# A change to a kernel

A Trainium2 kernel in raw Bass. Each change is traced through the code before it is run; then its result is given, and at the end why.

## The inputs

From the reference program:

~~~python
kernel_name = 'mk_decoder_postln_d1_seqx_r8_bb0b5a'
~~~

The reference program's inputs, by name, type and shape:

~~~text
x: float32 [16, 128, 128]
ctx_1024: float32 [16, 128, 128]
L0_attn_Wq: float32 [128, 128]
L0_attn_bq: float32 [128]
L0_attn_Wk: float32 [128, 128]
L0_attn_bk: float32 [128]
L0_attn_Wv: float32 [128, 128]
L0_attn_bv: float32 [128]
L0_attn_Wo: float32 [128, 128]
L0_attn_bo: float32 [128]
L0_attn_Weq: float32 [128, 128]
L0_attn_beq: float32 [128]
L0_attn_Wek: float32 [128, 128]
L0_attn_bek: float32 [128]
L0_attn_amp_w: float32 [16, 128]
L0_attn_amp_b: float32 [16]
L0_attn_ph_w: float32 [16, 128]
L0_attn_ph_b: float32 [16]
L0_attn_mix_w: float32 [16, 8, 8]
L0_attn_mix_b: float32 [16, 8]
L0_attn_ln_g: float32 [128]
L0_attn_ln_b: float32 [128]
L0_xattn_Wq: float32 [128, 128]
L0_xattn_bq: float32 [128]
L0_xattn_Wk: float32 [128, 128]
L0_xattn_bk: float32 [128]
L0_xattn_Wv: float32 [128, 128]
L0_xattn_bv: float32 [128]
L0_xattn_Wo: float32 [128, 128]
L0_xattn_bo: float32 [128]
L0_ffn_gate_w: float32 [16, 128]
L0_ffn_w1: float32 [16, 128, 64]
L0_ffn_w3: float32 [16, 128, 64]
L0_ffn_w2: float32 [16, 64, 128]
~~~

## The kernel

This version passes the check below. Parts that the changes do not touch are left out, as marked.

~~~python
import math
from contextlib import ExitStack
import concourse.bass as bass
from concourse import mybir
F32 = mybir.dt.float32
BF16 = mybir.dt.bfloat16
U8 = mybir.dt.uint8
ACT = mybir.ActivationFunctionType
ALU = mybir.AluOpType
AX = mybir.AxisListType
NB = 16
S = 128
D = 128
H = 16
HD = D // H
NE = 16
INTER = 64
# ... lines 18 to 24 left out
NG = H // GH
Q_PART = (0, 0, 0, 1, 1, 2)
# ... lines 27 to 29 left out
KC = NE * INTER // 128
TC = 512
NCH = NB * S // TC
# ... lines 33 to 51 left out
def slot_batch(n):
    return Batch2(n // 4, n % 4)
# ... lines 54 to 56 left out
def build(nc, a, k, out):
    with ExitStack() as ctx:
        def sb(name, shape, dt=F32):
            return ctx.enter_context(nc.sbuf_tensor(name, shape, dt))
        def sem(name):
            return ctx.enter_context(nc.semaphore(name))
        ident = sb("ident", [128, 128])
        neg_ident = sb("neg_ident", [128, 128], BF16)
# ... lines 65 to 72 stand in the diff
        bias_perm = sb("bias_perm", [7, D])
        mix_n = sb("mix_n", [128, HD])
        mix_bd_n = sb("mix_bd_n", [128, H, HD])
        mix_bd = sb("mix_bd", [128, D])
        bv_cols = sb("bv_cols", [128, 128])
# ... lines 78 to 81 left out
        gate_t = sb("gate_t", [128, NE])
# ... lines 83 to 93 left out
        x_t = sb("x_t", [128, NB * S])
        c_t = sb("c_t", [128, NB * S])
# ... lines 96 to 105 left out
        w1 = sb("w1", [128, NE * INTER])
        w3 = sb("w3", [128, NE * INTER])
        w2 = sb("w2", [128, KC, D])
        pf = sb("pf", [128, 2, 2, S])
        rest = sb("rest", [128, 2, 2, S])
        parts = [sb(f"parts{p}", [128, 2, 3, 2, S], BF16) for p in range(2)]
        stk = [sb(f"stk{p}", [128, 2, H, 2, S], BF16) for p in range(2)]
        stk2 = [stk[k % 2][:].rearrange("p a h u t -> p a (h u t)")[:, :, k // 2 * H * S:k // 2 * H * S + H * S]
                .rearrange("p a (h t) -> p a h t", t=S) for k in range(4)]
        scr1 = nc.dram_tensor("parts1_dram", (NB, 2, 3, 128, 2, S), BF16, kind="Internal").ap()
        scr2 = nc.dram_tensor("parts2_dram", (NB, 2, 3, 128, S), BF16, kind="Internal").ap()
# ... lines 117 to 120 left out
        decayed_e = sb("decayed_e", [128, 2, GH, S])
        shift = sb("shift", [128, 2, GH], BF16)
        top = sb("top", [128, 2, H], BF16)
        top_t = sb("top_t", [128, 2, S], BF16)
        prob = [sb(f"prob{p}", [128, GH, S]) for p in range(2)]
        prob_t = [sb(f"prob_t{p}", [128, GH, S]) for p in range(2)]
        prob2 = prob + prob_t
        pvs = sb("pvs", [128, NG, S])
# ... lines 129 to 137 left out
        zero_col = sb("zero_col", [128, 1])
        stats = sb("stats", [128, 2, 6])
        mv = sb("mv", [128, 2, 2])
        veps = sb("veps", [128, 2])
        rstd = sb("rstd", [128, 2])
# ... lines 143 to 154 stand in the diff
        fveps = sb("fveps", [128, 4])
        frstd = sb("frstd", [128, 4])
        fout = sb("fout", [128, 4, D])
        x1 = x_tok
        x2 = c_tok
        bank = [ctx.enter_context(nc.psum_tensor(f"bank{i}", [128, 512], F32)) for i in range(8)]
# ... lines 161 to 170 left out
        in_ffn = sem("in_ffn")
# ... lines 172 to 177 left out
        stored = sem("stored")
        class Layer:
            def __init__(self, n, kinds, spills):
# ... lines 181 to 197 left out
                self.shifted = sem(f"shifted{n}")
# ... lines 199 to 204 left out
                self.pv_ev = sem(f"pv_ev{n}")
# ... lines 206 to 214 left out
        L1, L2 = Layer(1, slice(0, 2), 1), Layer(2, slice(0, 1), 1)
# ... lines 216 to 224 left out
        turn1 = sem("turn1")
        turn1_ev = sem("turn1_ev")
        x1_out = sem("x1_out")
        v2_mm = sem("v2_mm")
        v2_ready = sem("v2_ready")
# ... lines 230 to 236 stand in the diff
        route_t = sem("route_t")
        route_ev = sem("route_ev")
        gate_mm = sem("gate_mm")
# ... lines 240 to 246 stand in the diff
        inner_g = sem("inner_g")
        frs = sem("frs")
        FT = 10
# ... lines 250 to 259 stand in the diff
            sp.dma_start(ident[:], k["ident"]).then_inc(in_const, 16)
            def load_x(c, done):
                sp.dma_start(x_tok[:, 4 * c:4 * c + 4, :],
                             a["x"][4 * c:4 * c + 4].rearrange("b t d -> t b d")).then_inc(done, 16)
            names = ["L0_attn_Wq", "L0_attn_Weq", "L0_attn_Wk", "L0_attn_Wek", "L0_attn_Wv",
                     "L0_attn_Wo", "L0_xattn_Wq", "L0_xattn_Wk", "L0_xattn_Wv", "L0_xattn_Wo"]
            for i, n in enumerate(names):
                sp.dma_start(wn[:, i, :], a[n]).then_inc(in_qk if i < 4 else in_w, 16)
                if i == 3:
                    load_x(0, in_x0)
            for c in range(1, 4):
                load_x(c, in_x)
            for c in range(4):
# ... lines 273 to 279 stand in the diff
                             a["L0_ffn_w3"].rearrange("e h i -> h e i")).then_inc(in_ffn, 16)
                sp.dma_start(w2[:], a["L0_ffn_w2"].rearrange("(c e) i h -> (e i) c h", e=2)).then_inc(in_ffn, 16)
            def spill(L, b):
                sp.wait_ge(L.low, b.n + 1)
                if L is L1:
                    sp.dma_start(scr1[bass.ds(b.n, 1)].rearrange("b a c p u t -> p (b a c) u t"),
                                 parts[b.par][:].rearrange("p a c u t -> p (a c) u t")).then_inc(L.spilled[b.par], 16)
                else:
                    sp.dma_start(scr2[bass.ds(b.n, 1)].rearrange("b a c p t -> p (b a c) t"),
                                 parts[b.par][:, :, :, 0, :].rearrange("p a c t -> p (a c) t")
                                 ).then_inc(L.spilled[b.par], 16)
            def stack(L, b):
                sp.wait_ge(L.spilled[b.par], b.pair * L.spill_step + L.spill_step)
                if L is L1:
                    if not isinstance(b.n, int) or b.n >= 2:
                        sp.wait_ge(L.scores, NG * b.n - NG)
                    stacked = L.stacked[b.par]
                else:
                    if not isinstance(b.n, int) or b.n >= 4:
                        sp.wait_ge(L.shifted, NG * b.n - 3 * NG)
                    else:
                        sp.wait_ge(L1.scores, NG * NB - (NG if b.n == 0 else 0))
                    stacked = L.stacked[b.buf]
                if L is L1:
                    src = scr1[bass.ds(b.n, 1)].rearrange("b a c (f h) u t -> a (b c) f (h u t)", h=H)
                    dst = stk[b.par][:].rearrange("p a h u t -> p a (h u t)")
                else:
                    src = scr2[bass.ds(b.n, 1)].rearrange("b a c (f h) t -> a (b c) f (h t)", h=H)
                    dst = stk2[b.buf].rearrange("p a h t -> p a (h t)")
                n = HD
                for at, reps in ((0, 3), (3, 2), (5, 1)):
                    part = Q_PART[at]
                    for r in range(reps):
                        sp.dma_start(dst[(at + r) * n:(at + r + 1) * n, 0, :], src[0, part]
                                     ).then_inc(stacked, 16)
                    sp.dma_start(dst[at * n:(at + reps) * n, 1, :],
                                 src[1, 0:reps].rearrange("c r x -> (c r) x")
                                 ).then_inc(stacked, 16)
            def pair1(p):
                for par in range(2):
# ... lines 320 to 322 left out
                    if isinstance(p, int) and p == 0:
                        sp.wait_ge(zeroed[par], 1)
# ... lines 325 to 328 left out
            with sp.Fori(1, NB // 2 - 1) as p:
# ... lines 330 to 335 left out
                        spill(L2, b.back(-1))
                    stack(L2, b)
            spill(L2, Batch2(0, 0))
            quad2(0)
# ... lines 340 to 348 stand in the diff
            def rows(dst, src):
                n = src.shape[0]
                pool.dma_start(dst, src.unsqueeze(0).broadcast_to([128, n])).then_inc(in_rows, 16)
            for r, n in enumerate(("L0_attn_bq", "L0_attn_beq", "L0_attn_bk", "L0_attn_bek", "L0_xattn_bq",
                                   "L0_xattn_bk", "L0_attn_bv")):
                pool.dma_start(bias_rows[r:r + 1, :], a[n].unsqueeze(0)).then_inc(in_bias, 16)
# ... lines 355 to 363 left out
            pool.memset(stk[1][:].rearrange("p a h u t -> p (a h u t)").bitcast(F32), 0.0).then_inc(zeroed[1], 1)
# ... lines 365 to 369 left out
            def remainder(L, b):
# ... lines 371 to 373 left out
                pool.tensor_tensor(rest[:, :, L.kinds, :], pf[:, :, L.kinds, :], parts[b.par][:, :, 0, L.kinds, :],
                                   ALU.subtract).then_inc(L.rest, 1)
            def lowest(L, b):
                pool.wait_ge(L.mid, b.n + 1)
                with nc.allow_low_precision(reason="the third of three parts"):
                    pool.tensor_tensor(parts[b.par][:, :, 2, L.kinds, :], rest[:, :, L.kinds, :],
                                       parts[b.par][:, :, 1, L.kinds, :], ALU.subtract).then_inc(L.low, 1)
            def mix_values(b):
# ... lines 382 to 385 left out
                row = vsz[:, bass.ds(b.n, 1), :].rearrange("p b n -> p (b n)")
                val = row[:, 0:D]
                sup = row[:, D:2 * D].rearrange("p (h f) -> p h f", f=HD)
                c1 = coef[:, 0, bass.ds(b.n, 1), :].rearrange("p b h -> p (b h)").unsqueeze(2)
                c2 = coef[:, 1, bass.ds(b.n, 1), :].rearrange("p b h -> p (b h)").unsqueeze(2)
                ma = mixa[:].rearrange("p (h f) -> p h f", f=HD)
                mb = mixb[:].rearrange("p (h f) -> p h f", f=HD)
                pool.tensor_tensor(ma, sup, c1.broadcast_to([128, H, HD]), ALU.mult).then_inc(L1.v_step, 1)
                pool.tensor_tensor(mb[:, :, 1:HD], sup[:, :, 0:HD - 1], c2.broadcast_to([128, H, HD - 1]),
                                   ALU.mult).then_inc(L1.v_step, 1)
                pool.tensor_tensor(mb[:, :, 0:1], sup[:, :, HD - 1:HD], c2, ALU.mult).then_inc(L1.v_step, 1)
# ... lines 397 to 401 left out
            def inverse_root(b, which):
# ... lines 403 to 416 left out
                pool.tensor_tensor(neg_bias[:, c], neg_mean[:, c], rstd[:, c], ALU.mult).then_inc(root[which], 1)
            def gain_and_sum(b):
                pool.wait_ge(centre, b.n + 1)
                pool.tensor_tensor(gained[:], centred[:], ln_g[:], ALU.mult).then_inc(gain, 1)
# ... lines 421 to 425 left out
            def power(L, b, which, step, per, steps):
                pool.wait_ge(L.tail, b.n * steps + step)
# ... lines 428 to 454 left out
            pool.tensor_tensor(xb_all[:], x_tok[:], bo1[:].unsqueeze(1).broadcast_to([128, NB, D]),
                               ALU.add).then_inc(pool_set, 1)
            pool.tensor_tensor(xl_all[:], x_tok[:], ln_b[:].unsqueeze(1).broadcast_to([128, NB, D]),
# ... lines 458 to 461 left out
            with pool.Fori(3, 6) as p:
                pair1(p)
            pair1(6)
            def residual_bias(lo, hi):
                pool.wait_ge(x1_out, hi)
                pool.tensor_tensor(xb_all[:, lo:hi, :], x1[:, lo:hi, :],
                                   bo2[:].unsqueeze(1).broadcast_to([128, hi - lo, D]), ALU.add).then_inc(xb2, 1)
            def values2(b):
# ... lines 470 to 474 left out
                pool.tensor_copy(vmix[b.par][:, :, 0, :],
                                 v2_all[:, bass.ds(b.n, 1), :].rearrange("p b (h f) -> p (b h) f", f=HD)
                                 ).then_inc(L2.v_ready, 1)
            def slot2(b):
                if b.back(5).live:
                    power(L2, b.back(5), 0, 4, 1, TAIL2)
                if b.back(-3).live:
                    remainder(L2, b.back(-3))
                if b.back(1).live:
                    values2(b.back(1))
                if b.back(-3).live:
                    lowest(L2, b.back(-3))
# ... lines 487 to 498 left out
            slot2(slot_batch(0))
            slot1(9, 0)
            slot2(slot_batch(1))
            residual_bias(8, 12)
            slot1(9, 1)
            slot2(slot_batch(2))
            slot1(10, 0)
            slot2(slot_batch(3))
            residual_bias(12, NB)
            slot2(slot_batch(4))
            with pool.Fori(1, 3) as q:
                for i4 in range(1, 5):
# ... lines 511 to 519 stand in the diff
                if not isinstance(b.n, int) or b.n >= 1:
                    pe.wait_ge(L.proj_ev, b.n * 2)
                    if decayed:
                        pe.wait_ge(L.ent_ev, b.n * 2)
                    elif not isinstance(b.n, int) or b.n >= 5:
                        pe.wait_ge(L.top_t_ev, b.n - 4)
                xt = x_t[:, bass.ds(b.n * S, S)]
                if decayed:
                    for side in range(2):
                        for ent in range(2):
                            m = pe.matmul(bank[6][:, 256 * side + 128 * ent:256 * side + 128 * ent + 128],
                                          wqk1[:, side, ent, :, :].rearrange("p f h -> p (f h)"),
                                          xt, start=True, stop=True)
                else:
                    pe.matmul(bank[6][:, 0:128], xw_t[:, 0, :], xt, start=True, stop=True)
                    m = pe.matmul(bank[6][:, 128:256], xw_t[:, 1, :], c_t[:, bass.ds(b.n * S, S)],
                                  start=True, stop=True)
                m.then_inc(L.proj_done, 1)
            def score(b, g):
# ... lines 539 to 543 left out
                for j in range(GH):
                    m = pe.matmul(bank[g % 2][:, 128 * j:128 * j + 128], stk[b.par][:, 0, GH * g + j, 0, :],
                                  stk[b.par][:, 1, GH * g + j, 0, :], start=(j == 0), stop=True,
# ... lines 547 to 549 left out
                for j in range(GH):
                    m = pe.matmul(bank[2][:, 128 * j:128 * j + 128], stk[b.par][:, 0, GH * g + j, 1, :],
                                  stk[b.par][:, 1, GH * g + j, 1, :], start=True, stop=True)
                m.then_inc(L1.scores, 1)
            def subtract_max(b, g):
                u = b.n * NG + g
                pe.wait_ge(L1.maxed, u + 1)
                pe.matmul(bank[g % 2][:].rearrange("p (h t) -> p h t", h=GH), neg_ident[:],
                          shift[:, g % 2, :].unsqueeze(2).broadcast_to([128, GH, S]),
                          start=False, stop=True, skip_group_check=True).then_inc(L1.shifted, 1)
            def turn(b, g):
# ... lines 561 to 564 left out
                for j in range(GH):
                    t = pe.transpose(bank[3][:, 128 * j:128 * j + 128], prob[g % 2][:, j, :], ident[:])
# ... lines 567 to 587 left out
            def score_t(b, g):
# ... lines 589 to 602 left out
                m.then_inc(L2.shifted, 1)
            def weigh(L, b, g):
# ... lines 605 to 611 left out
                if g == 0:
                    pe.wait_ge(L.v_ready, b.n + 1)
                    if not isinstance(b.n, int) or b.n >= 2:
                        pe.wait_ge(L.pv_ev, b.n - 1)
# ... lines 616 to 620 left out
            def to_tokens(L, b, steps, read):
                pe.wait_ge(L.pv_ev, b.n + 1)
# ... lines 623 to 629 left out
            def turn_out(L, b):
                pe.wait_ge(L.normed, b.n + 1)
                pe.transpose(bank[7][:, 0:128], attn_o[:], ident[:]).then_inc(L.o_t, 1)
# ... lines 633 to 680 left out
            def slot2(bb):
                for g in range(NG):
                    unit2(bb, g)
# ... lines 684 to 688 left out
            pe.wait_ge(dve_set, DV_BIAS)
            pe.transpose(bank[3][:, 128:135], bias_perm[:], ident[0:7, 0:7])
            pe.transpose(bank[3][:, 135:142], bias_rows[:], ident[0:7, 0:7]).then_inc(pe_set, 1)
# ... lines 692 to 697 left out
            pe.wait_ge(dve_set, DV_QK)
# ... lines 699 to 707 left out
            pe.transpose(bank[2][:, 256:304], gates_n[:], ident[0:48, 0:48]).then_inc(pe_set, 1)
            project(L1, Batch(0, 1), True)
            pe.wait_ge(dve_set, DV_MIX)
            pe.transpose(bank[3][:, 0:128], mix_bd_n[:].rearrange("p h f -> p (h f)"), ident[:]).then_inc(pe_set, 1)
# ... lines 712 to 714 left out
            pe.wait_ge(dve_set, DV_SUP)
# ... lines 716 to 718 left out
            pe.wait_ge(dve_set, DV_WALL)
            pe.wait_ge(act_set, 4)
            for b in range(NB):
                if b >= 4:
                    pe.wait_ge(dve_set, DV_WALL + b - 3)
# ... lines 724 to 728 left out
            for c in range(4):
                pe.wait_ge(act_set, c + 2)
                for j in range(4):
                    t = pe.transpose(bank[C_BANK[c]][:, 128 * j:128 * j + 128], c_tok[:, 4 * c + j, :], ident[:])
# ... lines 733 to 735 left out
            def turn_chunk(x, c, to, done):
                for j in range(4):
                    t = pe.transpose(bank[to][:, 128 * j:128 * j + 128], x[:, 4 * c + j, :], ident[:])
                t.then_inc(done, 1)
# ... lines 740 to 766 left out
                turn_chunk(x1, c, 1, turn1)
            def logits(lo, hi, to):
                for b in range(lo, hi):
                    m = pe.matmul(bank[to][:, NE * (b - lo):NE * (b - lo) + NE], x_t[:, 128 * b:128 * b + 128],
# ... lines 771 to 781 stand in the diff
                    pe.wait_ge(L2.tail, 4 * TAIL2)
                    turn_chunk(x2, 0, 1, turn2)
                if n == 13:
                    pe.wait_ge(turn2_ev, 1)
# ... lines 786 to 794 left out
            with pe.Fori(2, 6) as p:
# ... lines 796 to 801 left out
            for n in range(NB + 1, NB + 3):
                for g in range(NG):
# ... lines 804 to 808 left out
                    unit2(slot_batch(n - NB - 1), g)
# ... lines 810 to 815 left out
            slot2(slot_batch(2))
            slot2(slot_batch(3))
            turn_x1(3)
            with pe.Fori(1, 3) as q:
                for i4 in range(4):
                    slot2(Batch2(q, i4))
            for n in range(12, NB + 3):
# ... lines 823 to 832 stand in the diff
                xt = x_t[:, bass.ds(c * TC, TC)]
                if late:
                    pe.wait_ge(silu, u - 1)
                pe.matmul(bank[kk % 2][:], w1[:, 128 * kk:128 * kk + 128], xt, start=True, stop=True
# ... lines 837 to 850 stand in the diff
                    m = pe.matmul(bank[6][:, 128 * t:128 * t + 128], actt[kk % 2][:, 128 * t:128 * t + 128],
                                  w2[:, kk, :], start=(kk == 0 and t == 0), stop=(kk == KC - 1),
                                  skip_group_check=True)
                m.then_inc(down, 1)
            def chunk(c):
                for kk in range(KC):
                    up(c, kk)
                    if kk >= 1:
                        down_product(c, kk - 1)
                    elif not isinstance(c, int) or c >= 1:
                        down_product(c - 1, KC - 1)
                    if isinstance(c, int):
                        route_second(c, kk)
            def route_second(c, kk):
                if (c, kk) == (0, 0):
                    slot2(slot_batch(NB + 3))
                if (c, kk) == (0, 2):
                    pe.wait_ge(L2.tail, NB * TAIL2)
                    turn_chunk(x2, 2, 7, turn2)
                if (c, kk) == (0, 3):
                    pe.wait_ge(turn2_ev, 3)
                    turn_chunk(x2, 3, 7, turn2)
# ... lines 873 to 883 stand in the diff
        @block.scalar
        def _(act):
            act.dma_start(decay[:], k["decay"]).then_inc(in_feat, 16)
            act.dma_start(mix_n[:], a["L0_attn_mix_w"].rearrange("h o d -> (h o) d")).then_inc(in_small, 16)
# ... lines 888 to 890 left out
            def take_projection(L, b, decayed):
# ... lines 892 to 895 left out
                at = 256 if decayed else 128
# ... lines 897 to 899 left out
                act.activation(pf[:, 1, 0, :], bank[6][:, at:at + 128], ACT.Identity,
                               bias=bias_t[:, col:col + 1]).then_inc(L.proj_ev, 1)
            def high(L, b, decayed):
# ... lines 903 to 907 left out
                act.copy(parts[b.par][:, :, 0, L.kinds, :], pf[:, :, L.kinds, :]).then_inc(L.high, 1)
            def middle(L, b):
                act.wait_ge(L.rest, b.n + 1)
                act.copy(parts[b.par][:, :, 1, L.kinds, :], rest[:, :, L.kinds, :]).then_inc(L.mid, 1)
            def exponent(L, b, g):
                u = b.n * NG + g
                act.wait_ge(L.shifted, u + 1)
# ... lines 915 to 918 left out
            def exponent2(b, g):
                u = b.n * NG + g
                act.wait_ge(L2.shifted, u + 1)
# ... lines 922 to 928 left out
            def take_top(b):
# ... lines 930 to 932 left out
                if not isinstance(b.n, int) or b.n >= 2:
                    act.wait_ge(L2.shifted, NG * b.n - NG)
                act.copy(top_t[0:H, b.par, :], bank[6][0:H, 256:256 + S // 2].bitcast(BF16)).then_inc(L2.top_t_ev, 1)
            def take_turned(L, b, g):
# ... lines 937 to 940 left out
                act.copy(prob_t[g % 2][:].rearrange("p h t -> p (h t)"), bank[3][:]).then_inc(L.turned_ev, 1)
            def take_pv(L, b):
# ... lines 943 to 947 left out
                act.copy(pvs[:].rearrange("p g t -> p (g t)"), bank[4 + b.par][:]).then_inc(L.pv_ev, 1)
            def take_out(L, b):
# ... lines 950 to 954 left out
                act.copy(attn_ot[:], bank[7][:, 0:128]).then_inc(L.o_t_ev, 1)
# ... lines 956 to 991 left out
            def unit2(bb, g):
# ... lines 993 to 998 left out
                if isinstance(bb.n, int) and (bb.n, g) == (15, 0):
                    route_exponent(0, NB // 2, 2)
# ... lines 1001 to 1008 left out
            def slot2(bb):
                for g in range(NG):
                    unit2(bb, g)
            def take_x(c):
                act.wait_ge(pe_set, PE_X[c])
                act.copy(x_t[:, 512 * c:512 * c + 512], bank[X_BANK[c]][:]).then_inc(act_set, 1)
            def take_c(c):
                act.wait_ge(pe_set, PE_C + c + 1)
                act.copy(c_t[:, 512 * c:512 * c + 512], bank[C_BANK[c]][:]).then_inc(act_set, 1)
            take_x(0)
            act.wait_ge(dve_set, DV_COLS)
# ... lines 1020 to 1028 left out
            act.wait_ge(dve_set, DV_WALL + NB)
# ... lines 1030 to 1039 left out
            def take_chunk(c, frm, made, done):
                act.wait_ge(made, c + 1)
                act.copy(x_t[:, 512 * c:512 * c + 512], bank[frm][:]).then_inc(done, 1)
            def begin2(n, g):
# ... lines 1044 to 1049 left out
                if n in (14, 15, 16):
                    b = Batch2(0, n - 14)
                    if g == 0:
                        take_projection(L2, b, False)
                    if g == 1:
                        high(L2, b, False)
                    if g == 3:
# ... lines 1057 to 1064 stand in the diff
            def route_first(n):
                if n in (12, 13):
                    take_chunk(n - 12, 1, turn2, turn2_ev)
                if n == 17:
                    take_shares(0, 1)
# ... lines 1070 to 1072 left out
            with act.Fori(3, 6) as p:
# ... lines 1074 to 1079 left out
            for n in range(NB + 1, NB + 3):
                for g in range(NG):
                    unit1(Batch(n // 2, n % 2), g)
                    unit2(slot_batch(n - NB - 1), g)
                take_chunk(n - NB, 1, turn1, turn1_ev)
            for n in range(NB + 3, NB + 5):
                for g in range(NG):
                    unit1(Batch(n // 2, n % 2), g)
                    unit2(slot_batch(n - NB - 1), g)
            norm_x1(Batch(NB // 2 - 1, 1))
            take_chunk(3, 1, turn1, turn1_ev)
            with act.Fori(1, 3) as q:
                for i4 in range(4):
                    slot2(Batch2(q, i4))
            for n in range(12, NB + 3):
                slot2(slot_batch(n))
                route_first(n)
            def gate(c, kk):
# ... lines 1098 to 1104 stand in the diff
                if kk == 0:
                    slot2(slot_batch(NB + 3))
# ... lines 1107 to 1116 stand in the diff
        @block.vector
        def _(dve):
            made = [0]
            def step(ins):
                made[0] += 1
                ins.then_inc(dve_set, 1)
                return made[0]
# ... lines 1124 to 1127 left out
            def entangled(b):
# ... lines 1129 to 1132 left out
                dve.tensor_scalar(pf[:, 0, 1, :], bank[6][:, 128:256], bias_t[:, 1:2], SCALE * ENT, ALU.add, ALU.mult
# ... lines 1134 to 1136 left out
            dve.memset(stk[0][:].rearrange("p a h u t -> p (a h u t)").bitcast(F32), 0.0).then_inc(zeroed[0], 1)
            step(dve.memset(half_pi[:], math.pi / 2))
            dve.memset(top_t[:].rearrange("p a t -> p (a t)").bitcast(F32), 0.0).then_inc(zeroed[2], 1)
            dve.wait_ge(in_bias, 7 * 16)
            n = step(dve.tensor_copy(bias_perm[:].rearrange("r (f h) -> r f h", h=H),
                                     bias_rows[:].rearrange("r (h f) -> r f h", f=HD)))
            assert n == DV_BIAS
            dve.wait_ge(pe_set, PE_QK)
            for i in range(4):
                n = step(dve.tensor_copy(wqk1[:, i // 2, i % 2, :, :],
                                         bank[0][:, 128 * i:128 * i + 128].rearrange("p (h f) -> p f h", f=HD)))
            assert n == DV_QK
            dve.wait_ge(pe_set, PE_BIAS)
            step(dve.tensor_copy(bias_t[:, 0:6], bank[3][:, 128:134]))
            n = step(dve.tensor_copy(bias_t[:, 6:7], bank[3][:, 141:142]))
            after(n)
            step(dve.tensor_scalar(bias_q[:, 0:1], bias_t[:, 0:1], SCALE, None, ALU.mult))
            n = step(dve.tensor_scalar(bias_q[:, 1:2], bias_t[:, 4:5], SCALE, None, ALU.mult))
            assert n == DV_COLS
            dve.wait_ge(in_small, 5 * 16)
# ... lines 1157 to 1163 stand in the diff
            entangled(Batch(0, 0))
            dve.wait_ge(in_const, 16)
            step(dve.tensor_scalar(neg_ident[:], ident[:], -1.0, None, ALU.mult))
            step(dve.tensor_copy(ident_bf[:], ident[:]))
            dve.wait_ge(pe_set, PE_W - 1)
            step(dve.tensor_copy(wall[:, 0:D], bank[1][:, 0:128]))
            step(dve.tensor_copy(wo_t[:], bank[1][:, 128:256]))
            for i in range(2):
                step(dve.tensor_copy(xw_t[:, i, :].rearrange("p (f h) -> p f h", h=H),
                                     bank[1][:, 256 + 128 * i:384 + 128 * i].rearrange("p (h f) -> p f h", f=HD)))
            dve.wait_ge(pe_set, PE_W)
            step(dve.tensor_copy(xw_t[:, 2:4, :].rearrange("p a n -> p (a n)"), bank[2][:, 0:256]))
            step(dve.tensor_copy(wall[:, 2 * D:VSZ], bank[2][:, 256:288]))
            step(dve.tensor_copy(gate_t[:], bank[2][:, 288:304]))
            dve.wait_ge(pe_set, PE_MIX)
            n = step(dve.tensor_copy(mix_bd[:], bank[3][:, 0:128]))
            assert n == DV_SUP
            entangled(Batch(0, 1))
            dve.wait_ge(in_rows, 9 * 16)
            step(dve.tensor_copy(row_bias[:, 0:D], row_in[:, 0:D]))
            step(dve.tensor_copy(row_bias[:, 2 * D:VSZ], row_in[:, 2 * D:VSZ]))
            dve.wait_ge(pe_set, PE_SUP)
            step(dve.tensor_copy(wall[:, D:2 * D], bank[0][:, 0:128]))
            n = step(dve.tensor_tensor(row_bias[:, D:2 * D], bank[0][:, 128:256], row_in[:, D:2 * D], ALU.add))
            assert n == DV_WALL
            entangled(Batch(1, 0))
            after(n)
            for b in range(NB):
                dve.wait_ge(pe_set, PE_VSZ + b + 1)
                n = step(dve.tensor_tensor(vsz[:, b, :], bank[b % 4][:, 0:VSZ], row_bias[:], ALU.add))
# ... lines 1194 to 1196 left out
            for p in range(2):
                n = step(dve.memset(bank[4 + p][:], 0.0))
            assert n == DV_END
            def mixing_factors():
                dve.wait_ge(gate_step, 5)
                dve.tensor_scalar(ph_t[:, 5], ph_t[:, 0], SUP / 2, SUP / 2, ALU.mult, ALU.add).then_inc(gate_step, 1)
                dve.tensor_tensor(ph_t[:, 3], ph_t[:, 2], ph_t[:, 2], ALU.mult).then_inc(gate_step, 1)
                dve.wait_ge(gate_step, 7)
                dve.tensor_tensor(ph_t[:, 4], ph_t[:, 2], ph_t[:, 4], ALU.mult).then_inc(gate_step, 1)
                dve.tensor_scalar(ph_t[:, 3], ph_t[:, 3], -2.0, 1.0, ALU.mult, ALU.add).then_inc(gate_step, 1)
                dve.wait_ge(gate_step, 9)
                dve.tensor_tensor(ph_t[:, 1], ph_t[:, 4], ph_t[:, 5], ALU.mult).then_inc(gate_step, 1)
                dve.tensor_tensor(coef[:, 0], ph_t[:, 3], ph_t[:, 5], ALU.mult).then_inc(gate_step, 1)
                dve.wait_ge(gate_step, 11)
                dve.tensor_scalar(coef[:, 1], ph_t[:, 1], 2.0, None, ALU.mult).then_inc(gate_step, 1)
            def pick(L, b, g):
# ... lines 1213 to 1217 left out
                dve.tensor_tensor(decayed_e[:, g % 2], bank[2][:].rearrange("p (h t) -> p h t", h=GH),
                                  decay[:].unsqueeze(1).broadcast_to([128, GH, S]), ALU.mult).then_inc(L.picked, 1)
            def maximum(b, g):
                u = b.n * NG + g
                dve.wait_ge(L1.picked, u + 1)
                if not isinstance(u, int) or u >= 2:
                    dve.wait_ge(L1.shifted, u - 1)
# ... lines 1225 to 1240 left out
            def divide(L, b):
# ... lines 1242 to 1249 left out
                dve.tensor_tensor(attn_o[:].rearrange("p (h f) -> p h f", f=HD), o[:, :, 0:HD],
                                  rden[:].unsqueeze(2).broadcast_to([128, H, HD]), ALU.mult).then_inc(L.normed, 1)
# ... lines 1252 to 1267 left out
            def norm_out(L, b, which, src, dst, steps, need):
                dve.wait_ge(L.rstd, need)
                dve.tensor_scalar(dst[:, bass.ds(b.n, 1), :].rearrange("p b n -> p (b n)"), src,
                                  mv[:, which, 0:1], rstd[:, which:which + 1],
                                  ALU.subtract, ALU.mult).then_inc(L.tail, 1)
# ... lines 1273 to 1281 left out
            def add_residual(b):
# ... lines 1283 to 1285 left out
                dve.tensor_tensor(res[:], bank[7][:, 128:256],
                                  xb_all[:, bass.ds(b.n, 1), :].rearrange("p b n -> p (b n)"),
# ... lines 1288 to 1298 left out
            def normalise(b):
# ... lines 1300 to 1303 left out
                dve.tensor_tensor(attn_o[:].rearrange("p (h f) -> p h f", f=HD), o[:, :, 0:HD],
                                  rden[:].unsqueeze(2).broadcast_to([128, H, HD]), ALU.mult).then_inc(L1.normed, 1)
# ... lines 1306 to 1336 left out
            def unit2(bb, g):
# ... lines 1338 to 1343 left out
                if g == 0 and bb.back(4).live:
                    divide(L2, bb.back(4))
                if g == 1 and bb.back(5).live:
                    c = bb.back(5)
# ... lines 1348 to 1354 stand in the diff
                    unit2(bb, g)
            def values(c):
                dve.wait_ge(v2_mm, c + 1)
                dve.tensor_tensor(v2_all[:, 4 * c:4 * c + 4, :],
                                  bank[6][:].rearrange("p (b n) -> p b n", b=4),
                                  bv2[:].unsqueeze(1).broadcast_to([128, 4, D]), ALU.add).then_inc(v2_ready, 1)
# ... lines 1361 to 1365 left out
            with dve.Fori(3, 6) as p:
# ... lines 1367 to 1375 left out
            for n in range(NB + 1, NB + 5):
                for g in range(NG):
                    unit1(n // 2, n % 2, g)
                    unit2(slot_batch(n - NB - 1), g)
            done = [0]
            def rstep(ins):
                done[0] += 1
                ins.then_inc(route, 1)
                dve.wait_ge(route, done[0])
            def route_stage(n, lo, hi, at):
                def by_expert(t):
                    return t.unsqueeze(2).broadcast_to([128, hi - lo, NE])
                r = [rt[:, i, lo:hi, :] for i in range(8)]
                q = [rsm[:, i, lo:hi] for i in range(4)]
                if n == 0:
                    lg = bank[at][:, 0:(hi - lo) * NE].rearrange("p (b e) -> p b e", e=NE)
                    dve.wait_ge(route_mm, 1 if lo == 0 else 2)
                    rstep(dve.tensor_reduce(q[0], lg, AX.X, ALU.max))
                    rstep(dve.tensor_tensor(r[0], lg, by_expert(q[0]), ALU.subtract))
                elif n == 1:
                    dve.wait_ge(route_exp, 1 if lo == 0 else 2)
                    for b in range(lo, hi):
                        last = dve.max(r8[:, b, :], rt[:, 1, b, :])
                    rstep(last)
                    fourth = r8[:, lo:hi, TOPK - 1:TOPK].broadcast_to([128, hi - lo, NE])
                    rstep(dve.tensor_tensor(r[2], r[1], fourth, ALU.is_gt))
                    rstep(dve.tensor_tensor(r[3], r[1], fourth, ALU.is_equal))
                elif n == 2:
                    rstep(dve.tensor_reduce(q[1], r[2], AX.X, ALU.add))
                    rstep(dve.tensor_scalar(q[2], q[1], -1.0, float(TOPK), ALU.mult, ALU.add))
                    scan(r, 3, 1, 4)
                elif n == 3:
                    scan(r, 4, 2, 5)
                    scan(r, 5, 4, 4)
                elif n == 4:
                    scan(r, 4, 8, 5)
                    rstep(dve.tensor_tensor(r[6], r[5], by_expert(q[2]), ALU.is_le))
                elif n == 5:
# ... lines 1414 to 1437 stand in the diff
            for n in range(13, NB + 3):
# ... lines 1439 to 1455 stand in the diff
                    dve.wait_ge(down, c * KC + KC)
                    dve.tensor_tensor(fres[:], bank[6][:].rearrange("p (b n) -> p b n", b=4),
                                      x2[:, bass.ds(c * 4, 4), :], ALU.add).then_inc(ftail, 1)
                    dve.wait_ge(ftail, at + 1)
# ... lines 1460 to 1465 left out
                    dve.wait_ge(ftail, at + 5)
                    dve.tensor_scalar(fveps[:], fmv[:, :, 1], EPS, None, ALU.add).then_inc(ftail, 1)
                else:
                    dve.wait_ge(frs, c + 1)
                    if not isinstance(c, int) or c >= 1:
                        dve.wait_ge(stored, c * 16)
                    for t in range(4):
                        dve.tensor_scalar(fout[:, t, :], fres[:, t, :], fmv[:, t, 0:1], frstd[:, t:t + 1],
                                          ALU.subtract, ALU.mult).then_inc(ftail, 1)
            def chunk(c):
                for kk in range(KC):
                    glu_step(c, kk)
                    if isinstance(c, int) and (c, kk) == (0, 0):
                        b = slot_batch(NB - 1)
                        residual(L2, b, TAIL2)
                        moments(L2, b, 0, res[:], TAIL2, 1)
                    if isinstance(c, int) and (c, kk) == (0, 1):
                        norm_out(L2, slot_batch(NB - 1), 0, res[:], x2, TAIL2, NB)
                    if kk in (1, 3) and (not isinstance(c, int) or c >= 1):
                        finish(c - 1, kk // 2)
                    if isinstance(c, int) and (c, kk) in ROUTE_AT:
                        route_stage(ROUTE_AT.index((c, kk)), NB // 2, NB, 7)
            chunk(0)
            chunk(1)
            with dve.Fori(2, NCH) as c:
                chunk(c)
            finish(NCH - 1, 0)
            finish(NCH - 1, 1)
_OUTS = [((NB, S, D), "float32")]
def kernel(**inputs):
    import numpy as _np
    import concourse.bacc as _bacc
    from concourse import mybir as _mybir
# ... lines 1499 to 1514 stand in the diff
    for name in inputs:
        v = _np.ascontiguousarray(inputs[name])
        arrays[f"in_{name}_dram"] = v
        args[name] = nc.dram_tensor(f"in_{name}_dram", v.shape, _mybir.dt.from_np(v.dtype), kind="ExternalInput").ap()
    for name, v in consts.items():
        v = _np.ascontiguousarray(v.astype(_np.float32))
        arrays[f"const_{name}_dram"] = v
        kargs[name] = nc.dram_tensor(f"const_{name}_dram", v.shape, _mybir.dt.from_np(v.dtype), kind="ExternalInput").ap()
    outs = []
    for i, (shape, dtype) in enumerate(_OUTS):
        outs.append(nc.dram_tensor(f"out_{i}_dram", shape, _mybir.dt.from_np(_np.dtype(dtype)), kind="ExternalOutput").ap())
# ... lines 1526 to 1528 left out
~~~

## The check

Each version is built for the chip and then run in the instruction-level simulator with its race detector on. The run must end, and the outputs must be finite and agree with the reference within bounds. A version can fail by a data race, a semaphore race, a deadlock, NaN or inf, wrong values, a read of memory that it has not written, or a refusal by the build. The simulator fills memory that was never written with NaN and refuses most reads of bytes that still belong to an earlier tile. The race detector takes semaphore waits and drains, with what follows from them, as order. Queue order serves between TensorE's matmuls and transposes, except in the row-tile case below; on another engine it does not order a compute instruction's write after an earlier compute instruction's read, whatever the distance. It also counts as data races, when nothing orders them, two engines on one PSUM bank and 32-partition quadrant, reads included; two matmuls from different row tiles of one tiling mode into one bank and quadrant; and two Pool instructions in which different Q7 cores both read or both write the same 16 partitions, the cores being counted from each operand's start partition. A wait on an engine's compute instruction covers its earlier compute instructions. Most reads of SBUF or PSUM bytes last written under another tensor's name are refused, padding included.

## Change 1, to the kernel above

~~~diff
--- before.py
+++ after.py
@@ -65,8 +65,6 @@
         ident_bf = sb("ident_bf", [128, 128], BF16)
         decay = sb("decay", [128, S])
         head_mask = sb("head_mask", [128, H])
-        sel_f = sb("sel_f", [128, KC, 128])
-        sel = sb("sel", [128, KC, 128], BF16)
         wn = sb("wn", [128, 10, D])
         gates_n = sb("gates_n", [48, D])
         bias_rows = sb("bias_rows", [7, D])
@@ -143,12 +141,14 @@
         rt = vsz[:].rearrange("p b n -> p (b n)")[:, 0:8 * NB * NE].rearrange("p (a b e) -> p a b e", a=8, b=NB)
         r8 = sb("r8", [128, NB, 8])
         rsm = sb("rsm", [128, 4, NB])
-        s3 = sb("s3", [128, NB, 3, NE], BF16)
-        st = sb("st", [128, NB * S], BF16)
+        shares = sb("shares", [128, 2, NE, NB // 2])
+        shares_t = sb("shares_t", [128, 2, S])
+        shares_dram = nc.dram_tensor("shares_dram", (2, NE, NB // 2 * S), F32, kind="Internal").ap()
         scratch = stk[0][:].rearrange("p a h u t -> p (a h u t)").bitcast(F32)
         sg = [scratch[:, TC * p:TC * p + TC] for p in range(2)]
         h1 = [scratch[:, TC * (2 + p):TC * (3 + p)] for p in range(2)]
         actt = [scratch[:, TC * (4 + p):TC * (5 + p)] for p in range(2)]
+        share = [stk[1][:].rearrange("p a h u t -> p (a h u t)").bitcast(F32)[:, TC * kk:TC * kk + TC] for kk in range(KC)]
         fres = sb("fres", [128, 4, D])
         fstats = sb("fstats", [128, 4, 6])
         fmv = sb("fmv", [128, 4, 2])
@@ -230,7 +230,8 @@
         xb2 = sem("xb2")
         turn2 = sem("turn2")
         turn2_ev = sem("turn2_ev")
-        sel_ready = sem("sel_ready")
+        shares_out = sem("shares_out")
+        shared = [sem(f"shared{kk}") for kk in range(KC)]
         route_mm = sem("route_mm")
         route = sem("route")
         route_exp = sem("route_exp")
@@ -240,7 +241,7 @@
         up_mm = sem("up_mm")
         silu = sem("silu")
         glu = sem("glu")
-        glu_s = sem("glu_s")
+        weighted = sem("weighted")
         down = sem("down")
         ftail = sem("ftail")
         fst = sem("fst")
@@ -250,10 +251,10 @@
         PE_QK, PE_BIAS, PE_W, PE_MIX, PE_SUP, PE_VSZ, PE_C = 1, 2, 5, 6, 10, 10, 26
         PE_V2 = PE_C + 4
         PE_X = (3, 7, 8, 9)
-        DV_BIAS, DV_QK, DV_COLS, DV_MIX, DV_SUP, DV_WALL = 2, 6, 10, 11, 24, 28
+        DV_BIAS, DV_QK, DV_COLS, DV_MIX, DV_SUP, DV_WALL = 2, 6, 10, 11, 23, 27
         DV_END = DV_WALL + NB + 2
         X_BANK, C_BANK = (4, 5, 7, 4), (5, 7, 4, 5)
-        RT_S3 = 27
+        RT_STEPS = 22
         block = ctx.enter_context(nc.Block())
         @block.sync
         def _(sp):
@@ -273,7 +274,6 @@
                 sp.dma_start(c_tok[:, 4 * c:4 * c + 4, :],
                              a["ctx_1024"][4 * c:4 * c + 4].rearrange("b t d -> t b d")).then_inc(in_c, 16)
             def load_ffn():
-                sp.dma_start(sel_f[:], k["sel"].rearrange("p (c m) -> p c m", c=KC)).then_inc(in_ffn, 16)
                 sp.dma_start(w1[:].rearrange("p (e i) -> p e i", e=NE),
                              a["L0_ffn_w1"].rearrange("e h i -> h e i")).then_inc(in_ffn, 16)
                 sp.dma_start(w3[:].rearrange("p (e i) -> p e i", e=NE),
@@ -340,9 +340,32 @@
             with sp.Fori(1, 3) as q:
                 quad2(q)
             quad2(3)
-            with sp.Fori(0, NCH) as c:
+            def spill_shares(half):
+                sp.wait_ge(route_ev, half + 1)
+                sp.dma_start(shares_dram[half].rearrange("e (b t) -> (e b) t", t=S), shares_t[:, half, :]
+                             ).then_inc(shares_out, 16)
+                sp.wait_ge(shares_out, half * 16 + 16)
+            def load_share(c, kk):
+                if c >= 1:
+                    sp.wait_ge(weighted, (c - 1) * KC + kk + 1)
+                at = TC * (c % 2)
+                for e in range(2):
+                    sp.dma_start(share[kk][INTER * e:INTER * e + INTER, :],
+                                 shares_dram[c // 2, 2 * kk + e, at:at + TC].unsqueeze(0).broadcast_to([INTER, TC])
+                                 ).then_inc(shared[kk], 16)
+            def store(c):
                 sp.wait_ge(ftail, c * FT + FT)
-                sp.dma_start(out[bass.ds(c * 4, 4)].rearrange("b t d -> t b d"), fout[:]).then_inc(stored, 16)
+                sp.dma_start(out[c * 4:c * 4 + 4].rearrange("b t d -> t b d"), fout[:]).then_inc(stored, 16)
+            spill_shares(0)
+            sp.wait_ge(L2.shifted, NG * NB)
+            for c in range(NCH):
+                for kk in range(KC):
+                    load_share(c, kk)
+                if c == 1:
+                    spill_shares(1)
+                if c >= 1:
+                    store(c - 1)
+            store(NCH - 1)
             sp.wait_ge(stored, 16 * NCH)
         @block.gpsimd
         def _(pool):
@@ -511,9 +534,25 @@
                     slot2(Batch2(q, 0).back(-i4))
             for n in range(13, NB + 5):
                 slot2(slot_batch(n))
-            with pool.Fori(0, NCH) as c:
+            def weight(c, kk):
+                u = c * KC + kk
+                pool.wait_ge(shared[kk], c * 32 + 32)
+                pool.wait_ge(silu, u + 1)
+                if not isinstance(u, int) or u >= 2:
+                    pool.wait_ge(glu, u - 1)
+                pool.tensor_tensor(h1[kk % 2], sg[kk % 2], share[kk], ALU.mult).then_inc(weighted, 1)
+            def final_root(c):
                 pool.wait_ge(ftail, c * FT + 6)
                 pool.tensor_tensor(frstd[:], fveps[:], minus_half[:, 0:4], ALU.pow).then_inc(frs, 1)
+            def chunk(c):
+                for kk in range(KC):
+                    weight(c, kk)
+                    if kk == 2 and (not isinstance(c, int) or c >= 1):
+                        final_root(c - 1)
+            chunk(0)
+            with pool.Fori(1, NCH) as c:
+                chunk(c)
+            final_root(NCH - 1)
         @block.tensor
         def _(pe):
             def project(L, b, decayed):
@@ -771,11 +810,9 @@
                                   gate_t[:], start=True, stop=True)
                 m.then_inc(route_mm, 1)
             def turn_shares(half, to):
-                pe.wait_ge(route, (half + 1) * RT_S3)
-                for j in range(NB // 2):
-                    t = pe.transpose(bank[to][0:48, 64 * j:64 * j + 64].bitcast(BF16),
-                                     s3[:, NB // 2 * half + j, :, :].rearrange("p a e -> p (a e)"), ident_bf[:])
-                t.then_inc(route_t, 1)
+                pe.wait_ge(route, (half + 1) * RT_STEPS)
+                pe.transpose(bank[to][:, 0:128], shares[:, half, :, :].rearrange("p e b -> p (e b)"), ident[:]
+                             ).then_inc(route_t, 1)
             def route_first(n):
                 if n == 12:
                     pe.wait_ge(turn1_ev, 4)
@@ -823,10 +860,7 @@
                 slot2(slot_batch(n))
                 route_first(n)
             pe.wait_ge(L2.exped, NG * NB)
-            pe.wait_ge(L2.pv_ev, NB)
-            pe.wait_ge(route_ev, 1)
-            pe.wait_ge(in_ffn, 4 * 16)
-            pe.wait_ge(sel_ready, 1)
+            pe.wait_ge(in_ffn, 3 * 16)
             def up(c, kk):
                 u = c * KC + kk
                 late = not isinstance(u, int) or u >= 2
@@ -837,14 +871,11 @@
                           ).then_inc(gate_mm, 1)
                 if late:
                     pe.wait_ge(glu, u - 1)
-                pe.matmul(bank[2 + kk % 2][:], w3[:, 128 * kk:128 * kk + 128], xt, start=True, stop=True)
-                if late:
-                    pe.wait_ge(glu_s, u - 1)
-                pe.matmul(bank[4 + kk % 2][:], sel[:, kk, :], st[:, bass.ds(c * TC, TC)], start=True, stop=True
+                pe.matmul(bank[2 + kk % 2][:], w3[:, 128 * kk:128 * kk + 128], xt, start=True, stop=True
                           ).then_inc(up_mm, 1)
             def down_product(c, kk):
                 u = c * KC + kk
-                pe.wait_ge(glu_s, u + 1)
+                pe.wait_ge(glu, u + 1)
                 if kk == 0 and (not isinstance(c, int) or c >= 1):
                     pe.wait_ge(ftail, c * FT - FT + 1)
                 for t in range(4):
@@ -873,11 +904,10 @@
                 if (c, kk) == (0, 4):
                     pe.wait_ge(turn2_ev, 4)
                     logits(NB // 2, NB, 7)
-                if (c, kk) == (1, 7):
+                if (c, kk) == (1, 5):
                     turn_shares(1, 7)
             chunk(0)
             chunk(1)
-            pe.wait_ge(route_ev, 2)
             with pe.Fori(2, NCH) as c:
                 chunk(c)
             down_product(NCH - 1, KC - 1)
@@ -1057,8 +1087,7 @@
                         middle(L2, b)
             def take_shares(half, frm):
                 act.wait_ge(route_t, half + 1)
-                act.copy(st[0:48, 1024 * half:1024 * half + 1024], bank[frm][0:48, :].bitcast(BF16)
-                         ).then_inc(route_ev, 1)
+                act.copy(shares_t[:, half, :], bank[frm][:, 0:128]).then_inc(route_ev, 1)
             def route_exponent(lo, hi, steps):
                 act.wait_ge(route, steps)
                 act.activation(rt[:, 1, lo:hi, :], rt[:, 0, lo:hi, :], ACT.Exp).then_inc(route_exp, 1)
@@ -1098,7 +1127,7 @@
                 u = c * KC + kk
                 act.wait_ge(gate_mm, u + 1)
                 if not isinstance(u, int) or u >= 2:
-                    act.wait_ge(glu, u - 1)
+                    act.wait_ge(weighted, u - 1)
                 act.activation(sg[kk % 2], bank[kk % 2][:], ACT.Silu).then_inc(silu, 1)
             for kk in range(KC):
                 gate(0, kk)
@@ -1107,10 +1136,11 @@
                 if kk in (2, 3):
                     take_chunk(kk, 7, turn2, turn2_ev)
                 if kk == 5:
-                    route_exponent(NB // 2, NB, RT_S3 + 2)
+                    route_exponent(NB // 2, NB, RT_STEPS + 2)
             for kk in range(KC):
                 gate(1, kk)
-            take_shares(1, 7)
+                if kk == 5:
+                    take_shares(1, 7)
             with act.Fori(2, NCH) as c:
                 for kk in range(KC):
                     gate(c, kk)
@@ -1157,7 +1187,6 @@
             n = step(dve.tensor_tensor(mix_bd_n[:], mix_n[:].unsqueeze(1).broadcast_to([128, H, HD]),
                                        head_mask[:].unsqueeze(2).broadcast_to([128, H, HD]), ALU.mult))
             assert n == DV_MIX
-            step(dve.memset(st[:], 0.0))
             n = step(dve.memset(bv_cols[:], 1.0))
             after(n)
             step(dve.tensor_scalar(bv_cols[:], bv_cols[:], bias_t[:, 6:7], None, ALU.mult))
@@ -1348,7 +1377,7 @@
                     norm_out(L2, c, 0, res[:], x2, TAIL2, c.n + 1)
                 if g == 3 and bb.back(4).live:
                     moments(L2, bb.back(4), 0, res[:], TAIL2, 1)
-                if n in (15, 16):
+                if n in (15, 16) and NG * (n - 15) + g < 7:
                     route_stage(NG * (n - 15) + g, 0, NB // 2, 1)
             def slot2(bb):
                 for g in range(NG):
@@ -1414,24 +1443,17 @@
                     rstep(dve.tensor_tensor(r[6], r[6], r[3], ALU.mult))
                     rstep(dve.tensor_tensor(r[6], r[6], r[2], ALU.add))
                     rstep(dve.tensor_tensor(r[6], r[6], r[1], ALU.mult))
-                elif n == 6:
+                else:
                     rstep(dve.tensor_reduce(q[3], r[6], AX.X, ALU.add))
                     rstep(dve.reciprocal(q[3], q[3]))
-                    rstep(dve.tensor_tensor(r[7], r[6], by_expert(q[3]), ALU.mult))
-                else:
-                    rstep(dve.tensor_copy(s3[:, lo:hi, 0, :], r[7]))
-                    rstep(dve.tensor_tensor(r[0], r[7], s3[:, lo:hi, 0, :], ALU.subtract))
-                    rstep(dve.tensor_copy(s3[:, lo:hi, 1, :], r[0]))
-                    rstep(dve.tensor_tensor(r[1], r[0], s3[:, lo:hi, 1, :], ALU.subtract))
-                    rstep(dve.tensor_copy(s3[:, lo:hi, 2, :], r[1]))
+                    rstep(dve.tensor_tensor(shares[:, lo // (NB // 2)].rearrange("p e b -> p b e"), r[6],
+                                            by_expert(q[3]), ALU.mult))
             def scan(r, src, sh, dst):
                 rstep(dve.tensor_copy(r[dst][:, :, 0:sh], r[src][:, :, 0:sh]))
                 rstep(dve.tensor_tensor(r[dst][:, :, sh:NE], r[src][:, :, sh:NE], r[src][:, :, 0:NE - sh], ALU.add))
             dve.wait_ge(xb2, 1)
             slot2(slot_batch(4))
             dve.wait_ge(xb2, 3)
-            dve.wait_ge(in_ffn, 4 * 16)
-            dve.tensor_copy(sel[:], sel_f[:]).then_inc(sel_ready, 1)
             with dve.Fori(1, 3) as q:
                 for i4 in range(1, 5):
                     slot2(Batch2(q, 0).back(-i4))
@@ -1439,17 +1461,15 @@
                 slot2(slot_batch(n))
             divide(L2, slot_batch(NB - 1))
             norm_out(L2, slot_batch(NB - 2), 0, res[:], x2, TAIL2, NB - 1)
-            assert done[0] == RT_S3, done[0]
-            ROUTE_AT = [(0, 5), (0, 6), (0, 7), (1, 0), (1, 2), (1, 4), (1, 5), (1, 6)]
+            assert done[0] == RT_STEPS, done[0]
+            ROUTE_AT = [(0, 5), (0, 6), (0, 7), (1, 0), (1, 1), (1, 2), (1, 3)]
             def glu_step(c, kk):
                 u = c * KC + kk
                 dve.wait_ge(up_mm, u + 1)
-                dve.wait_ge(silu, u + 1)
-                dve.tensor_tensor(h1[kk % 2], bank[2 + kk % 2][:], sg[kk % 2], ALU.mult).then_inc(glu, 1)
-                dve.wait_ge(glu, u + 1)
+                dve.wait_ge(weighted, u + 1)
                 if not isinstance(u, int) or u >= 2:
                     dve.wait_ge(down, u - 1)
-                dve.tensor_tensor(actt[kk % 2], bank[4 + kk % 2][:], h1[kk % 2], ALU.mult).then_inc(glu_s, 1)
+                dve.tensor_tensor(actt[kk % 2], bank[2 + kk % 2][:], h1[kk % 2], ALU.mult).then_inc(glu, 1)
             def finish(c, part):
                 at = c * FT
                 if part == 0:
@@ -1499,16 +1519,10 @@
     from concourse.bass_utils import run_bass_kernel_spmd as _run
     pos = _np.arange(S, dtype=_np.float64)
     p = _np.arange(128)
-    sel = _np.zeros((128, KC, 128))
-    for c in range(KC):
-        for e in range(2):
-            for part in range(3):
-                sel[NE * part + 2 * c + e, c, INTER * e:INTER * e + INTER] = 1.0
     consts = {
         "ident": _np.eye(128),
         "decay": _np.exp(-DECAY * _np.abs(pos[:, None] - pos[None, :])),
         "head_mask": (p[:, None] // HD == _np.arange(H)[None, :]),
-        "sel": sel.reshape(128, -1),
     }
     nc = _bacc.Bacc("TRN2", target_bir_lowering=False, num_devices=1)
     arrays, args, kargs = {}, {}, {}
~~~

### Trace

1. The diff, in order.
 - Buffers: `sel_f`, `sel`, `s3`, `st` go; `shares`, `shares_t`, DRAM `shares_dram` and the views `share[kk]` of `stk[1]` come.
 - Semaphores: `sel_ready` and `glu_s` go; `shares_out`, `shared[0..7]`, `weighted` come.
 - Constants: `DV_SUP` 24 to 23, `DV_WALL` 28 to 27, `RT_S3` 27 to `RT_STEPS` 22.
 - SP: no `sel` load; adds `spill_shares`, `load_share`, and an unrolled `store`.
 - Pool: adds `weight(c, kk)` and moves `final_root` inside `chunk`.
 - PE: one fp32 transpose per half in `turn_shares`; the `sel` matmul into banks 4/5 goes; `in_ffn` wait 64 to 48; waits on `L2.pv_ev`, `route_ev`, `sel_ready` go; half 1 turns at (1, 5).
 - ACT: `take_shares` copies into `shares_t`; `gate` waits on `weighted`; half 1 is taken at kk 5 of chunk 1.
 - DVE: one memset less; route stages are 7; `glu_step` waits on `up_mm` and `weighted` and writes `actt` from bank 2/3 and `h1`.
 - Host: constant `sel` goes.

2. Shapes and space. KC = 16*64/128 = 8, so `share` spans 8*512 fp32 = 16 KiB. `stk[1]` holds 2*16*2*128 bf16 = 16 KiB, so the last view ends at 4096 words, exactly inside. SBUF shrinks: 4 + 2 + 1.5 + 4 KiB leave and 1 + 1 KiB arrive. The transpose input is `shares[:, half]`, 16*8 = 128 columns, with output [128, 128] fp32 in one bank.

3. Constants. Exactly one `step` call leaves before `DV_SUP`, so 23 and 27 agree. The old stages 6 and 7 held 3 and 5 route steps, leaving 27 - 8 = 19 for stages 0 to 5. The new last stage has 3, giving 22. For slots 15 and 16, `NG * (n - 15) + g < 7` visits stages 0 to 6 once. `in_ffn` has three DMAs left, so 48 is right.

4. Are `stk[1]` bytes still read when SP loads the shares? SP waits `sp.wait_ge(L2.shifted, NG * NB)`, an increment from the last score matmul on PE. A wait on an engine's compute instruction covers its earlier compute instructions, and that includes the earlier L1 reads of `stk` on the same engine. Stack DMAs were issued and waited for before those matmuls. Reuse of `share[kk]` for chunk c waits `weighted >= (c - 1)*8 + kk + 1`, the Pool read of chunk c - 1. The views keep the name `stk1`, so the naming rule is met.

5. DRAM round trip. `spill_shares` waits for `shares_out >= half*16 + 16` before any load, which the Trainium skill on DMA requires, because two DMAs on one queue are not ordered by the queue. Each `shared[kk]` gets two DMAs of 16 per chunk, and Pool waits c*32 + 32. The next pair is issued only after Pool consumed the earlier pair, so no mixed count can satisfy the wait.

6. Operand legality. `weight` uses `sg`, `share` and `h1`, all SBUF, so Pool touches no PSUM. `glu_step` reads one PSUM operand, bank 2/3, and one SBUF operand. DVE no longer waits on `silu` directly, but `weighted` follows `silu` and DVE does not read `sg`.

7. Does SP reach the first share load? `spill_shares(0)` needs `route_ev >= 1`, from ACT's `take_shares(0, 1)` at n == 17, which needs PE's transpose and 22 route steps done by DVE in slots 15 and 16. DVE and ACT get there before their FFN chunks. `L2.shifted` reaches its total before PE passes `pe.wait_ge(L2.exped, NG * NB)`. The first share loads therefore proceed, and `shared[0]` reaches 32.

8. Does Pool reach `weight(0, 0)`? In Pool's program order it comes after `for n in range(13, NB + 5): slot2(slot_batch(n))`. The last trip is n = 20, `slot_batch(20)` = Batch2(5, 0). There `b.back(5)` is batch 15, the last live one, and `power(L2, b.back(5), 0, 4, 1, TAIL2)` runs. Its first line is `pool.wait_ge(L.tail, b.n * steps + step)`, which is `L2.tail >= 15*TAIL2 + 4`.

9. Who raises `L2.tail` past 15*TAIL2? The increments of batch 15 come from DVE's `residual` and `moments`, then `norm_out`. DVE's slots end at n = NB + 2 = 18, where `moments(L2, bb.back(4), ...)` covers batch 14. After them come `divide` for batch 15 and `norm_out` for batch 14, which completes batch 14's share of the count. Batch 15's `residual` and `moments` are issued only in DVE's `chunk(0)`, under `(c, kk) == (0, 0)`, after `glu_step(c, kk)` on the line above.

10. What does `glu_step(0, 0)` wait for now? `dve.wait_ge(up_mm, u + 1)` is met by PE's `up(0, 0)`, which has no dependence on `weighted` for u < 2. The next line is `dve.wait_ge(weighted, u + 1)`, that is `weighted >= 1`. The only increment of `weighted` is in Pool's `weight`, and its first call is `weight(0, 0)`. Before the change this spot waited on `up_mm` and `silu` only, with nothing from Pool, so DVE could reach batch 15's moments.

11. The circle. DVE stands in `glu_step(0, 0)` until Pool issues `weight(0, 0)`. Pool stands in slot 20's `power` until `L2.tail` reaches 15*TAIL2 + 4. Those increments lie behind `glu_step(0, 0)` on DVE. Could the count be met some other way? `norm_out(..., TAIL2, NB)` at (0, 1) waits for `L2.rstd` NB = 16, so Pool's sixteenth root is really required and batch 15 is live. It too lies later on DVE. Could Pool run `weight` first? Both are on Pool's own stream, and a wait stops that stream. No other engine raises either semaphore in the printed lines, so the circle holds on every schedule.

12. Remaining places. PE at (1, 5) waits for `route >= 44`, and DVE's last route stage sits at (1, 3), ahead of what PE needs there. `store(c - 1)` follows the loads of chunk c, which wait on chunk c - 1 weights and not on the store, so SP forms no circle. `gate` waits for `weighted >= u - 1`, which precedes the reuse of `sg[kk % 2]`. `h1` reuse waits `glu >= u - 1`. None of these shows an earlier fault.

13. Weighing. The share buffers, DRAM spill and counts hold in the printed lines. The circle between Pool's last `power` and DVE's first `glu_step` is certain on every schedule, and is met before any weighted product exists. The forecast is a hang.

Verdict before the run: it deadlocks (chance of passing: 3 in 100).

### Result

The version deadlocked.

~~~text
DeadlockException: Deadlock detected!
simulate(): machine quiescent with 42 timeline(s) still parked — deadlock:
  core 0 I-1408: parked on SemWait { wait: SyncWait { sync_type: semaphore, id: 183, ant_name: Some("tail2"), wait_mode: sem_ge_imm, wait_value: Some(79), wait_reg: None }, receive_overhead_ns: 35 }
  core 0 I-4263: parked on SemWait { wait: SyncWait { sync_type: semaphore, id: 223, ant_name: Some("glu"), wait_mode: sem_ge_imm, wait_value: Some(1), wait_reg: None }, receive_overhead_ns: 29 }
  core 0 I-519: parked on SemWait { wait: SyncWait { sync_type: semaphore, id: 224, ant_name: Some("weighted"), wait_mode: sem_ge_imm, wait_value: Some(1), wait_reg: None }, receive_overhead_ns: 0 }
[cut]
~~~

## Trying a fix

Steps 8 to 11 found this fault: `tail2` 79 is Pool's `power` for batch 15, DVE's `glu_step(0, 0)` waits for `weighted` 1, and `glu` 1 is PE's `down_product(0, 0)` behind it. Batch 15's residual and moments must precede that `glu_step`. The list is cut.

~~~diff
--- before.py
+++ after.py
@@ -1495,9 +1495,9 @@
             def chunk(c):
                 for kk in range(KC):
-                    glu_step(c, kk)
                     if isinstance(c, int) and (c, kk) == (0, 0):
                         b = slot_batch(NB - 1)
                         residual(L2, b, TAIL2)
                         moments(L2, b, 0, res[:], TAIL2, 1)
+                    glu_step(c, kk)
                     if isinstance(c, int) and (c, kk) == (0, 1):
                         norm_out(L2, slot_batch(NB - 1), 0, res[:], x2, TAIL2, NB)
~~~

PE reaches slot 19 after `up(0, 0)`, and ACT after `gate(0, 0)`; neither needs `weighted` or `glu`, so DVE can finish the moments, Pool its last root, and then `weight(0, 0)` runs. `norm_out` at (0, 1) stays behind two products that Pool can then supply. The risk is a hidden race from the dropped PE wait on `route_ev`: bank 1 is rewritten by `up(0, 1)`, though slot 19's left-out waits on ACT likely order it. Passing is more likely than not. Chance of passing: 79 in 100.

The patched version passed the check.

The run confirms the cure; the patched version was not run on a chip. "must precede" is too strong: issuing Pool's `weight(0, 0)` before slot 20 would also do. `weighted` 1 fits SP's `load_share(1, 0)` as well as DVE. Bank 1's order rests on left-out lines, as the forecast guessed.

## Why change 1 failed

The deciding rule is that a queue cannot issue past its own unmet wait. Before the change, DVE's first `glu_step` waited on PE, on ACT and on its own increment, never on Pool, so batch 15's moments could follow it. The Trainium skill on hangs lists unsatisfiable semaphore waits as a cause, so a chip would hang too (not run).

The trace in hindsight. The forecast was right, by the real cause; steps 8 to 11 decided it.

Step 10 is false in one detail: "Before the change this spot waited on `up_mm` and `silu` only". The old `glu_step(0, 0)` also held `dve.wait_ge(glu, u + 1)`, on DVE's own increment. Nothing came from Pool, so the conclusion stands.

The recounted numbers hold: 22 route steps, 44 at half 1, last slot 20, batch 15. The line that sets TAIL2 is left out; the message's count gives 5.

Step 4's claim that stack DMAs were waited for, and step 9's split of batch 15's counts, rested partly on left-out lines. The message supports step 9, and so does the patched version, which passed once `residual` and `moments` stood before `glu_step(0, 0)`.

To carry over. When a new stage on one engine becomes a producer for another engine's first step, check that everything the producing engine issues earlier can finish without work the waiting engine issues after that step.
